# State-space layer with causal convolution plus top-2 mixture of experts

A Trainium2 kernel in raw Bass, and a series of changes to it. Each change is traced through the code, then its result is given.

The kernel runs three phases over 64 tiles of 128 tokens, with `U` kept in SBUF between them and `partial` in DRAM. In `phase1` the vector and GPSIMD engines normalise each tile, the tensor engine transposes it and multiplies it with the projection, router, shared and expert weights, and the vector engine sums gated expert outputs into `acc`, while the front of the next tile is interleaved. The sync engine stores each `acc` slot to `partial`. `phase2` builds impulse responses by doubling matrix powers and applies them as Toeplitz matmuls with a carried state; `phase3` projects the result and adds `partial`. Within a phase, order between engines comes from counting semaphores; most slots are chosen by `q`.

## The inputs

The reference program's inputs, by name, type and shape:

~~~text
L0_attn_x: float32 [8, 1024, 256]
L0_attn_norm_w: float32 [256]
L0_attn_Win: float32 [256, 512]
L0_attn_b_in: float32 [512]
L0_attn_conv_w: float32 [512, 1, 4]
L0_attn_conv_b: float32 [512]
L0_attn_A: float32 [512, 16, 16]
L0_attn_Bm: float32 [512, 16, 1]
L0_attn_Cm: float32 [512, 1, 16]
L0_attn_Wout: float32 [512, 256]
L0_attn_b_out: float32 [256]
L0_ffn_centroids: float32 [16, 256]
L0_ffn_expert_biases: float32 [16]
L0_ffn_Wr: float32 [16, 256, 256]
L0_ffn_br: float32 [16, 256]
L0_ffn_Ws: float32 [2, 256, 256]
L0_ffn_bs: float32 [2, 256]
~~~

## The kernel

This version passes the check below.

~~~python
import numpy as np
import concourse.bass as bass
from concourse import mybir
from contextlib import ExitStack
F32 = mybir.dt.float32
U32 = mybir.dt.uint32
ALU = mybir.AluOpType
ACT = mybir.ActivationFunctionType
AX = mybir.AxisListType
P = 128
BATCH, SEQ, D = 8, 1024, 256
DIN, NST, TAPS = 512, 16, 4
NE, NSH, TOPK = 16, 2, 2
NTOK = BATCH * SEQ
NT = NTOK // P
NCH = SEQ // P
KD = D // P
KI = DIN // P
CG = P // NST
NG = DIN // CG
GB = 4
NB = NG // GB
CB = CG * GB
HALO = TAPS - 1
PAIRS = NE // 2
LEVELS = 7
TROWS = 2 * P - 1
def wait_apart(eng, sem, value, passed):
    eng.wait_ge(sem, value)
    eng.sem_inc(passed, 1)
def phase1(nc, t, U, partial):
    ctx = ExitStack()
    with ctx:
        def sb(name, shape, dt=F32):
            return ctx.enter_context(nc.sbuf_tensor(name, shape, dt))
        def pb(name, shape, dt=F32):
            return ctx.enter_context(nc.psum_tensor(name, shape, dt))
        def sem(name):
            return ctx.enter_context(nc.semaphore(name))
        W = sb("W", [P, KD, NE * D])
        WS = sb("WS", [P, KD, D])
        WSraw = sb("WSraw", [P, KD, NSH, D])
        WIN = sb("WIN", [P, KD, DIN])
        CT = sb("CT", [P, KD, NE])
        normw = sb("normw", [P, KD])
        bin_ = sb("bin_", [P, KI])
        convw = sb("convw", [P, KI, TAPS])
        convb = sb("convb", [P, KI])
        ebias = sb("ebias", [P, NE])
        BR = sb("BR", [NE + 1, D])
        brow = sb("brow", [1, NSH + 1, D])
        ident = sb("ident", [P, P])
        iota = sb("iota", [P, NE])
        keep = sb("keep", [P, NT])
        mhalf = sb("mhalf", [P, 1])
        epsln = sb("epsln", [P, 1])
        epsrms = sb("epsrms", [P, 1])
        X = sb("X", [P, 2, D])
        bn = sb("bn", [P, 2, 6])
        mv = sb("mv", [P, 2, 2])
        veps = sb("veps", [P, 2])
        rstd = sb("rstd", [P, 2])
        msq = sb("msq", [P, 2])
        msqe = sb("msqe", [P, 2])
        rrms = sb("rrms", [P, 2])
        XH = sb("XH", [P, 2, 2, D])
        XT = sb("XT", [P, 2, 2 * KD, P])
        acc = sb("acc", [P, 2, D])
        uT = sb("uT", [P, 2, KI, HALO + P])
        vT = sb("vT", [P, KI, P])
        sc = sb("sc", [P, NE])
        scm = sb("scm", [P, NE])
        smax = sb("smax", [P, 1])
        ex = sb("ex", [P, NE])
        esum = sb("esum", [P, 1])
        rsum = sb("rsum", [P, 1])
        pr = sb("pr", [P, NE])
        top8 = sb("top8", [P, 8])
        idx8 = sb("idx8", [P, 8], U32)
        idxf = sb("idxf", [P, 8])
        gate1 = sb("gate1", [P, NE])
        gate2 = sb("gate2", [P, NE])
        gate = sb("gate", [P, 2, NE + 1])
        gT = sb("gT", [NE + 1, P])
        psX = pb("psX", [P, 2 * KD, P])
        psU = pb("psU", [P, KI, P])
        psV = pb("psV", [P, KI, P])
        psG = pb("psG", [P, 512])
        psS = pb("psS", [P, 512])
        psF = [pb(f"psF{n}", [P, 2, D]) for n in range(2)]
        s_passed = sem("p1_waits_passed")
        s_const = sem("p1_const_loaded")
        s_w = sem("p1_weights_loaded")
        s_wr = sem("p1_expert_weights_loaded")
        s_prep = sem("p1_weights_prepared")
        s_x = [sem(f"p1_x_loaded{q}") for q in range(2)]
        s_bn = sem("p1_bn_stats")
        s_mv = sem("p1_mean_var")
        s_pool = sem("p1_pool_steps")
        s_rstd = sem("p1_rstd")
        s_rrms = sem("p1_rrms")
        s_xn = sem("p1_xn")
        s_h = sem("p1_h")
        s_r0 = sem("p1_residual")
        s_psX = sem("p1_transposed")
        s_XT = sem("p1_XT")
        s_psU = sem("p1_projected")
        s_u = sem("p1_u")
        s_conv = sem("p1_conv_steps")
        s_halo = sem("p1_halo")
        s_psV = sem("p1_v_transposed")
        s_U = sem("p1_U_written")
        s_psG = sem("p1_scores")
        s_gs = sem("p1_gate_steps")
        s_scm = sem("p1_scores_shifted")
        s_ex = sem("p1_exp")
        s_gate = sem("p1_gate")
        s_gTps = sem("p1_gate_transposed")
        s_gT = sem("p1_gT")
        s_psS = sem("p1_shared")
        s_psF = sem("p1_expert_pair")
        s_free = sem("p1_expert_bank_free")
        s_acc = sem("p1_accumulated")
        s_st = [sem(f"p1_partial_stored{q}") for q in range(2)]
        NCONST = 11
        GSTEPS = 8
        xs, rs = t["x"], partial
        block = ctx.enter_context(nc.Block())
        @block.sync
        def _(sp):
            for dst, src in ((CT[:], t["cT"]), (normw[:], t["normw"]), (bin_[:], t["b_in"]),
                             (convw[:], t["conv_w"]), (convb[:], t["conv_b"]), (ebias[:], t["ebias"]),
                             (BR[1:NE + 1, :], t["br"]), (brow[:, 0:NSH, :], t["bs"]),
                             (brow[:, NSH, :], t["b_out"]), (ident[:], t["ident"]), (iota[:], t["iota"])):
                sp.dma_start(dst, src).then_inc(s_const, 16)
            def load(i, n, q, steady):
                if steady:
                    wait_apart(sp, s_r0, i - 1, s_passed)
                sp.dma_start(X[:, q, :], xs[bass.ts(i, P), :]).then_inc(s_x[q], 16)
            def store(i, q):
                wait_apart(sp, s_acc, (NE + 1) * (i + 1), s_passed)
                sp.dma_start(rs[bass.ts(i, P), :], acc[:, q, :]).then_inc(s_st[q], 16)
            load(0, 0, 0, False)
            sp.dma_start(WIN[:], t["win"]).then_inc(s_w, 16)
            sp.dma_start(WSraw[:], t["ws"]).then_inc(s_w, 16)
            sp.dma_start(keep[:], t["keep"]).then_inc(s_w, 16)
            load(1, 0, 1, False)
            for e in range(4):
                n = NE * D // 4
                sp.dma_start(W[:, :, e * n:(e + 1) * n], t["wr"][:, :, e * n:(e + 1) * n]).then_inc(s_wr, 16)
            with sp.Fori(0, NT // 2 - 1) as p:
                for q in range(2):
                    load(2 * p + 2 + q, p + 1, q, True)
                    store(2 * p + q, q)
            for q in range(2):
                store(NT - 2 + q, q)
            for q in range(2):
                sp.wait_ge(s_st[q], 16 * (NT // 2))
        @block.gpsimd
        def _(pool):
            nc.gpsimd.memset(epsln[:], 1e-5)
            nc.gpsimd.memset(epsrms[:], 1e-6)
            nc.gpsimd.memset(mhalf[:], -0.5).then_inc(s_pool, 1)
            pool.wait_ge(s_pool, 1)
            def stats(i, q):
                pool.wait_ge(s_mv, i + 1)
                if not isinstance(i, int) or i >= 2:
                    pool.wait_ge(s_h, i - 1)
                nc.gpsimd.tensor_tensor(veps[:, q:q + 1], mv[:, q, 1:2], epsln[:], ALU.add).then_inc(s_pool, 1)
                pool.wait_ge(s_pool, 4 * i + 2)
                nc.gpsimd.tensor_tensor(rstd[:, q:q + 1], veps[:, q:q + 1], mhalf[:], ALU.pow).then_inc(s_rstd, 1)
                pool.wait_ge(s_rstd, i + 1)
                nc.gpsimd.tensor_tensor(msq[:, q:q + 1], rstd[:, q:q + 1], rstd[:, q:q + 1], ALU.mult).then_inc(s_pool, 1)
                pool.wait_ge(s_pool, 4 * i + 3)
                nc.gpsimd.tensor_tensor(msqe[:, q:q + 1], msq[:, q:q + 1], mv[:, q, 1:2], ALU.mult).then_inc(s_pool, 1)
                pool.wait_ge(s_pool, 4 * i + 4)
                nc.gpsimd.tensor_tensor(veps[:, q:q + 1], msqe[:, q:q + 1], epsrms[:], ALU.add).then_inc(s_pool, 1)
                pool.wait_ge(s_pool, 4 * i + 5)
                nc.gpsimd.tensor_tensor(rrms[:, q:q + 1], veps[:, q:q + 1], mhalf[:], ALU.pow).then_inc(s_rrms, 1)
            stats(0, 0)
            stats(1, 1)
            with pool.Fori(1, NT // 2) as p:
                stats(2 * p, 0)
                stats(2 * p + 1, 1)
        @block.scalar
        def _(act):
            act.wait_ge(s_const, 16 * NCONST)
            def front(i, q):
                act.wait_ge(s_psX, i + 1)
                nc.scalar.activation(XT[:, q, :, :], psX[:], ACT.Copy).then_inc(s_XT, 1)
                act.wait_ge(s_psU, i + 1)
                act.wait_ge(s_halo, i + 1)
                for j in range(KI):
                    last = nc.scalar.activation(uT[:, q, j, HALO:HALO + P], psU[:, j, :], ACT.Identity,
                                                bias=bin_[:, j:j + 1])
                last.then_inc(s_u, 1)
                act.wait_ge(s_scm, i + 1)
                nc.scalar.activation(ex[:], scm[:], ACT.Exp, accum_out=esum[:]).then_inc(s_ex, 1)
                act.wait_ge(s_psV, i + 1)
                nc.scalar.activation(U[:, i, :], psV[:].rearrange("p a b -> p (a b)"), ACT.Copy).then_inc(s_U, 1)
                act.wait_ge(s_gTps, i + 1)
                nc.scalar.activation(gT[:], psG[0:NE + 1, 0:P], ACT.Copy).then_inc(s_gT, 1)
            front(0, 0)
            front(1, 1)
            with act.Fori(1, NT // 2) as p:
                front(2 * p, 0)
                front(2 * p + 1, 1)
        @block.tensor
        def _(pe):
            pe.wait_ge(s_const, 16 * NCONST)
            pe.wait_ge(s_prep, 1)
            def transposes(i, q):
                pe.wait_ge(s_h, i + 1)
                pe.wait_ge(s_XT, i)
                for j in range(2 * KD):
                    last = nc.tensor.transpose(psX[:, j, :], XH[:, q, j // KD, (j % KD) * P:(j % KD + 1) * P],
                                               ident[:])
                last.then_inc(s_psX, 1)
            def project(i, q):
                pe.wait_ge(s_XT, i + 1)
                pe.wait_ge(s_u, i)
                for j in range(KI):
                    for k in range(KD):
                        last = nc.tensor.matmul(psU[:, j, :], WIN[:, k, j * P:(j + 1) * P], XT[:, q, KD + k, :],
                                                start=(k == 0), stop=(k == KD - 1))
                last.then_inc(s_psU, 1)
                pe.wait_ge(s_gT, i)
                for k in range(KD):
                    last = nc.tensor.matmul(psG[:, 0:NE], XT[:, q, k, :], CT[:, k, :],
                                            start=(k == 0), stop=(k == KD - 1))
                last.then_inc(s_psG, 1)
            def turn(i, q):
                pe.wait_ge(s_conv, 16 * (i + 1))
                pe.wait_ge(s_U, i)
                for j in range(KI):
                    last = nc.tensor.transpose(psV[:, j, :], vT[:, j, :], ident[:])
                last.then_inc(s_psV, 1)
                pe.wait_ge(s_gate, i + 1)
                nc.tensor.transpose(psG[0:NE + 1, 0:P], gate[:, q, :], ident[:]).then_inc(s_gTps, 1)
            def pair(i, q, e):
                pe.wait_ge(s_free, PAIRS * i + e + 1)
                for k in range(KD):
                    last = nc.tensor.matmul(psF[e % 2][:].rearrange("p a b -> p (a b)"), XT[:, q, k, :],
                                            W[:, k, e * 2 * D:(e + 1) * 2 * D], start=(k == 0), stop=(k == KD - 1))
                last.then_inc(s_psF, 1)
            def shared(i, q):
                pe.wait_ge(s_acc, (NE + 1) * i)
                pe.wait_ge(s_gT, i + 1)
                for k in range(KD):
                    nc.tensor.matmul(psS[:, 0:D], XT[:, q, k, :], WS[:, k, :], start=(k == 0), stop=False)
                nc.tensor.matmul(psS[:, 0:D], gT[:], BR[:], start=False, stop=True).then_inc(s_psS, 1)
            def main(i, q, nxt):
                shared(i, q)
                for e in range(PAIRS):
                    pair(i, q, e)
                    if nxt is not None and e == 0:
                        transposes(*nxt)
                    if nxt is not None and e == 2:
                        project(*nxt)
                    if nxt is not None and e == PAIRS - 2:
                        turn(*nxt)
            transposes(0, 0)
            project(0, 0)
            turn(0, 0)
            pe.wait_ge(s_wr, 16 * 4)
            with pe.Fori(0, NT // 2 - 1) as p:
                main(2 * p, 0, (2 * p + 1, 1))
                main(2 * p + 1, 1, (2 * p + 2, 0))
            main(NT - 2, 0, (NT - 1, 1))
            main(NT - 1, 1, None)
        @block.vector
        def _(dve):
            dve.wait_ge(s_const, 16 * NCONST)
            dve.wait_ge(s_w, 16 * 3)
            nc.vector.tensor_tensor(brow[:, 0, :], brow[:, 0, :], brow[:, 1, :], ALU.add).then_inc(s_gs, 1)
            for k in range(KD):
                nc.vector.tensor_scalar(WIN[:, k, :], WIN[:, k, :], normw[:, k:k + 1], None, ALU.mult)
            nc.vector.tensor_tensor(WS[:], WSraw[:, :, 0, :], WSraw[:, :, 1, :], ALU.add).then_inc(s_gs, 1)
            nc.vector.memset(uT[:, 0, :, 0:HALO], 0.0).then_inc(s_halo, 1)
            dve.wait_ge(s_gs, 2)
            nc.vector.tensor_scalar(WS[:], WS[:], 1.0 / NSH, None, ALU.mult)
            nc.vector.scalar_tensor_tensor(BR[0:1, :], brow[:, 0, :], 1.0 / NSH, brow[:, NSH, :],
                                           ALU.mult, ALU.add)
            nc.vector.memset(gate[:, :, 0:1], 1.0).then_inc(s_prep, 1)
            dve.sem_inc(s_free, 2)
            def norm(i, q, n):
                dve.wait_ge(s_x[q], 16 * n)
                nc.vector.bn_stats(bn[:, q, :], X[:, q, :]).then_inc(s_bn, 1)
                wait_apart(dve, s_bn, i + 1, s_passed)
                nc.vector.bn_aggr(mv[:, q, :], bn[:, q, :]).then_inc(s_mv, 1)
            def apply(i, q):
                dve.wait_ge(s_mv, i + 1)
                dve.wait_ge(s_rstd, i + 1)
                nc.vector.tensor_scalar(XH[:, q, 0, :], X[:, q, :], mv[:, q, 0:1], rstd[:, q:q + 1],
                                        ALU.subtract, ALU.mult).then_inc(s_xn, 1)
                dve.wait_ge(s_xn, i + 1)
                dve.wait_ge(s_rrms, i + 1)
                nc.vector.tensor_scalar(XH[:, q, 1, :], XH[:, q, 0, :], rrms[:, q:q + 1], None,
                                        ALU.mult).then_inc(s_h, 1)
            def residual(i, q):
                dve.wait_ge(s_st[q], 16 * ((i - q) // 2) if isinstance(i, int) else 8 * (i - q))
                nc.vector.scalar_tensor_tensor(acc[:, q, :], XH[:, q, 0, :], 2.0, X[:, q, :],
                                               ALU.mult, ALU.add).then_inc(s_r0, 1)
            def scores(i, q):
                b = GSTEPS * i + 2
                dve.wait_ge(s_psG, i + 1)
                nc.vector.tensor_tensor(sc[:], psG[:, 0:NE], ebias[:], ALU.add).then_inc(s_gs, 1)
                dve.wait_ge(s_gs, b + 1)
                nc.vector.reduce_max(smax[:], sc[:], AX.X).then_inc(s_gs, 1)
                dve.wait_ge(s_gs, b + 2)
                nc.vector.tensor_scalar(scm[:], sc[:], smax[:], None, ALU.subtract).then_inc(s_scm, 1)
            def gates(i, q):
                b = GSTEPS * i + 4
                dve.wait_ge(s_ex, i + 1)
                nc.vector.reciprocal(rsum[:], esum[:]).then_inc(s_gs, 1)
                dve.wait_ge(s_gs, b + 1)
                nc.vector.tensor_scalar(pr[:], ex[:], rsum[:], None, ALU.mult).then_inc(s_gs, 1)
                wait_apart(dve, s_gs, b + 2, s_passed)
                nc.vector.max(top8[:], pr[:]).then_inc(s_gs, 1)
                wait_apart(dve, s_gs, b + 3, s_passed)
                nc.vector.max_index(idx8[:], top8[:], pr[:]).then_inc(s_gs, 1)
                dve.wait_ge(s_gs, b + 4)
                nc.vector.tensor_copy(idxf[:], idx8[:]).then_inc(s_gs, 1)
                dve.wait_ge(s_gs, b + 5)
                nc.vector.scalar_tensor_tensor(gate1[:], iota[:], idxf[:, 0:1], pr[:], ALU.is_equal, ALU.mult)
                nc.vector.scalar_tensor_tensor(gate2[:], iota[:], idxf[:, 1:2], pr[:], ALU.is_equal,
                                               ALU.mult).then_inc(s_gs, 1)
                dve.wait_ge(s_gs, b + 6)
                nc.vector.tensor_tensor(gate[:, q, 1:NE + 1], gate1[:], gate2[:], ALU.add).then_inc(s_gate, 1)
            def conv(i, q, nxt_halo):
                dve.wait_ge(s_u, i + 1)
                if not isinstance(i, int) or i >= 1:
                    dve.wait_ge(s_psV, i)
                for k in range(TAPS):
                    for j in range(KI):
                        src, w = uT[:, q, j, k:k + P], convw[:, j, k:k + 1]
                        if k == 0:
                            op = nc.vector.tensor_scalar(vT[:, j, :], src, w, convb[:, j:j + 1], ALU.mult, ALU.add)
                        else:
                            dve.wait_ge(s_conv, 16 * i + 4 * (k - 1) + j + 1)
                            op = nc.vector.scalar_tensor_tensor(vT[:, j, :], src, w, vT[:, j, :], ALU.mult, ALU.add)
                        op.then_inc(s_conv, 1)
                if nxt_halo is not None:
                    nc.vector.tensor_scalar(uT[:, 1 - q, :, 0:HALO], uT[:, q, :, P:P + HALO],
                                            keep[:, nxt_halo], None, ALU.mult).then_inc(s_halo, 1)
            def experts(i, q, pairs):
                for e in pairs:
                    dve.wait_ge(s_psF, PAIRS * i + e + 1)
                    for a in range(2):
                        n = (NE + 1) * i + 2 * e + a + 1
                        dve.wait_ge(s_acc, n)
                        op = nc.vector.scalar_tensor_tensor(
                            acc[:, q, :], psF[e % 2][:, a, :], gate[:, q, 1 + 2 * e + a:2 + 2 * e + a],
                            acc[:, q, :], ALU.mult, ALU.add).then_inc(s_acc, 1)
                    dve.wait_ge(s_acc, n + 1)
                    dve.sem_inc(s_free, 1)
            def main(i, q, nxt):
                if nxt is not None:
                    ni, nq, n = nxt
                    norm(ni, nq, n)
                dve.wait_ge(s_psS, i + 1)
                dve.wait_ge(s_r0, i + 1)
                nc.vector.tensor_tensor(acc[:, q, :], psS[:, 0:D], acc[:, q, :], ALU.add).then_inc(s_acc, 1)
                if nxt is not None:
                    apply(ni, nq)
                experts(i, q, (0, 1))
                if nxt is not None:
                    residual(ni, nq)
                experts(i, q, (2, 3))
                if nxt is not None:
                    scores(ni, nq)
                experts(i, q, (4,))
                if nxt is not None:
                    gates(ni, nq)
                experts(i, q, (5,))
                if nxt is not None:
                    conv(ni, nq, None if isinstance(ni, int) and ni == NT - 1 else
                         (slice(ni + 1, ni + 2) if isinstance(ni, int) else bass.ds(ni + 1, 1)))
                experts(i, q, (6, 7))
            norm(0, 0, 1)
            apply(0, 0)
            residual(0, 0)
            scores(0, 0)
            gates(0, 0)
            conv(0, 0, slice(1, 2))
            with dve.Fori(0, NT // 2 - 1) as p:
                main(2 * p, 0, (2 * p + 1, 1, p + 1))
                main(2 * p + 1, 1, (2 * p + 2, 0, p + 2))
            main(NT - 2, 0, (NT - 1, 1, NT // 2))
            main(NT - 1, 1, None)
def phase2(nc, t, U, table):
    ctx = ExitStack()
    with ctx:
        def sb(name, shape, dt=F32):
            return ctx.enter_context(nc.sbuf_tensor(name, shape, dt))
        def pb(name, shape, dt=F32):
            return ctx.enter_context(nc.psum_tensor(name, shape, dt))
        def sem(name):
            return ctx.enter_context(nc.semaphore(name))
        A1 = sb("A1", [P, NG, NST])
        A1T = sb("A1T", [P, NG, NST])
        Bv = sb("Bv", [P, NG])
        Cv = sb("Cv", [P, NG])
        own = sb("own", [P, CG])
        ident = sb("ident2", [P, P])
        zero = sb("zero", [NG, (P - 1) * CG])
        Dm = sb("Dm", [P, GB, P])
        DTm = sb("DTm", [P, GB, P])
        D128 = sb("D128", [P, 2, GB, P])
        XR = sb("XR", [P, GB, P + NST])
        YR = sb("YR", [P, 2, GB, P + 1 + NST])
        Bblk = sb("Bblk", [P, GB, CG])
        KT = sb("KT", [P, GB, CG])
        QG = sb("QG", [P, 2, GB, P])
        TO = sb("TO", [P, GB, P, CG])
        US = sb("US", [P, CB, NT])
        QS = sb("QS", [NT, GB, P])
        q0 = sb("q0", [P, GB, BATCH, NCH])
        H = sb("H", [P, GB, BATCH, NCH])
        HM = sb("HM", [P, 2, CG, NT])
        psA = pb("psA", [P, GB, P])
        psB = pb("psB", [P, GB, P])
        psK = pb("psK", [P, GB, P])
        psQ = pb("psQ", [NT, GB, P])
        psR = pb("psR", [P, GB, NT])
        psT = [pb(f"psT{n}", [P, CG, NT]) for n in range(2)]
        s_passed = sem("p2_waits_passed")
        s_c = sem("p2_const")
        s_zero = sem("p2_zero")
        s_tz = sem("p2_table_zeroed")
        s_init = sem("p2_block_start")
        s_initd = sem("p2_block_start_diagonal")
        s_y1 = sem("p2_first_step")
        s_y1c = sem("p2_first_step_copied")
        s_lev = sem("p2_level_done")
        s_cp = sem("p2_level_copied")
        s_dg = sem("p2_level_diagonal")
        s_dgt = sem("p2_level_diagonal_t")
        s_psK = sem("p2_impulse")
        s_KT = sem("p2_impulse_copied")
        s_kst = sem("p2_impulse_stored")
        s_qgp = sem("p2_qg_transposed")
        s_QG = sem("p2_QG")
        s_TO = sem("p2_toeplitz")
        s_US = sem("p2_US")
        s_psQ = sem("p2_state_input")
        s_QS = sem("p2_state_input_copied")
        s_qT = sem("p2_state_input_turned")
        s_q0 = sem("p2_q0")
        s_rec = sem("p2_recurrence")
        s_H = sem("p2_state")
        s_HM = sem("p2_state_spread")
        s_T = sem("p2_chunk_out")
        s_Uo = sem("p2_out_written")
        to_elem = CG
        block = ctx.enter_context(nc.Block())
        NCONST = 6
        @block.sync
        def _(sp):
            for dst, src in ((A1[:], t["A"]), (A1T[:], t["AT"]), (Bv[:], t["B"]), (Cv[:], t["C"]),
                             (own[:], t["own"]), (ident[:], t["ident"])):
                sp.dma_start(dst, src).then_inc(s_c, 16)
            sp.wait_ge(s_zero, 1)
            sp.dma_start(bass.AP(table, P * CG, [[TROWS * CG, NG], [1, (P - 1) * CG]]), zero[:]).then_inc(s_tz, 16)
            sp.wait_ge(s_tz, 16)
            def put(k):
                wait_apart(sp, s_KT, k + 1, s_passed)
                sp.dma_start(bass.AP(table, k * (GB * TROWS * CG), [[CG, P], [TROWS * CG, GB], [1, CG]]),
                             KT[:]).then_inc(s_kst, 16)
            def get(k):
                wait_apart(sp, s_kst, 16 * (k + 1), s_passed)
                wait_apart(sp, s_T, GB * k, s_passed)
                for j in range(GB):
                    sp.dma_start(TO[:, j, :, :], bass.AP(table, k * (GB * TROWS * CG) + j * TROWS * CG,
                                                         [[CG, P], [1, P * CG]])).then_inc(s_TO, 16)
            put(0)
            get(0)
            with sp.Fori(1, NB) as k:
                put(k)
                get(k)
            sp.wait_ge(s_TO, 16 * GB * NB)
        def spread(eng, out, compact, j):
            return eng.tensor_tensor(out[:, j, :].rearrange("p (c s) -> p c s", c=CG),
                                     compact.unsqueeze(1).to_broadcast([P, CG, NST]),
                                     own[:].unsqueeze(2).to_broadcast([P, CG, NST]), ALU.mult)
        @block.gpsimd
        def _(pool):
            nc.gpsimd.memset(zero[:], 0.0).then_inc(s_zero, 1)
            pool.wait_ge(s_c, 16 * NCONST)
            def prep(k):
                pool.wait_ge(s_lev, LEVELS * k)
                for j in range(GB):
                    last = spread(nc.gpsimd, DTm, A1T[:, k * GB + j, :], j)
                last.then_inc(s_initd, 1)
            def level(k, n):
                if n == LEVELS - 1:
                    return
                pool.wait_ge(s_cp, LEVELS * k + n + 1)
                for j in range(GB):
                    last = spread(nc.gpsimd, DTm, XR[:, j, P:P + NST], j)
                last.then_inc(s_dgt, 1)
            def gather(k):
                pool.wait_ge(s_psQ, k)
                pool.wait_ge(s_T, GB * k)
                src = U[:, :, bass.ds(k * CB, CB)] if not isinstance(k, int) else U[:, :, k * CB:(k + 1) * CB]
                nc.gpsimd.tensor_copy(US[:], src.rearrange("p n d -> p d n")).then_inc(s_US, 1)
            def mask(k, j):
                if not isinstance(k, int) or GB * k + j >= 2:
                    pool.wait_ge(s_T, GB * k + j - 1)
                nc.gpsimd.tensor_tensor(HM[:, j % 2, :, :],
                                        H[:, j, :, :].rearrange("p b c -> p (b c)").unsqueeze(1).to_broadcast([P, CG, NT]),
                                        own[:].unsqueeze(2).to_broadcast([P, CG, NT]), ALU.mult).then_inc(s_HM, 1)
            prep(0)
            for n in range(LEVELS):
                level(0, n)
            gather(0)
            def body(k, more):
                if more:
                    prep(k + 1)
                    for n in range(LEVELS):
                        level(k + 1, n)
                pool.wait_ge(s_H, NCH * (k + 1))
                for j in range(GB):
                    mask(k, j)
                if more:
                    gather(k + 1)
            body(0, True)
            with pool.Fori(1, NB - 1) as k:
                body(k, True)
            body(NB - 1, False)
        @block.tensor
        def _(pe):
            pe.wait_ge(s_c, 16 * NCONST)
            def first(k, q):
                pe.wait_ge(s_init, k + 1)
                pe.wait_ge(s_initd, k + 1)
                for j in range(GB):
                    last = nc.tensor.matmul(psB[:, j, 0:1], DTm[:, j, :], YR[:, q, j, P:P + 1], start=True, stop=True)
                last.then_inc(s_y1, 1)
            def level(k, q, n):
                m = 1 << n
                if n == 0:
                    pe.wait_ge(s_y1c, k + 1)
                else:
                    pe.wait_ge(s_dg, LEVELS * k + n)
                    pe.wait_ge(s_dgt, (LEVELS - 1) * k + n)
                for j in range(GB):
                    nc.tensor.matmul(psA[:, j, 0:m + NST], Dm[:, j, :], XR[:, j, P - m:P + NST], start=True, stop=True)
                for j in range(GB):
                    last = nc.tensor.matmul(psB[:, j, 0:m + 1 + NST],
                                            DTm[:, j, :], YR[:, q, j, P - m:P + 1 + NST], start=True, stop=True)
                last.then_inc(s_lev, 1)
            def finish(k, q):
                pe.wait_ge(s_cp, LEVELS * (k + 1))
                pe.wait_ge(s_QG, k)
                for j in range(GB):
                    last = nc.tensor.matmul(psK[:, j, 0:CG], YR[:, q, j, 1:P + 1], Bblk[:, j, :], start=True, stop=True)
                last.then_inc(s_psK, 1)
                pe.wait_ge(s_KT, k + 1)
                for j in range(GB):
                    last = nc.tensor.transpose(psK[:, j, :], XR[:, j, 0:P], ident[:])
                last.then_inc(s_qgp, 1)
            def state_input(k, q):
                pe.wait_ge(s_US, k + 1)
                pe.wait_ge(s_QG, k + 1)
                pe.wait_ge(s_QS, k)
                for c in range(CB):
                    j, e = c // CG, c % CG
                    last = nc.tensor.matmul(psQ[:, j, e * NST:(e + 1) * NST], US[:, c, :],
                                            QG[:, q, j, e * NST:(e + 1) * NST], start=True, stop=True)
                last.then_inc(s_psQ, 1)
                wait_apart(pe, s_QS, k + 1, s_passed)
                for j in range(GB):
                    last = nc.tensor.transpose(psR[:, j, :], QS[:, j, :], ident[0:NT, 0:NT])
                last.then_inc(s_qT, 1)
            def step(k, q, c):
                pe.wait_ge(s_H, NCH * k + c + 1)
                if c == 0:
                    pe.wait_ge(s_q0, k + 1)
                for j in range(GB):
                    last = nc.tensor.matmul(psR[:, j, 0:BATCH], D128[:, q, j, :], H[:, j, :, c], start=True, stop=True)
                last.then_inc(s_rec, 1)
            def outputs(k, q, j):
                n = GB * k + j
                if not isinstance(k, int) or n >= 2:
                    pe.wait_ge(s_Uo, n - 1)
                if j == 0:
                    pe.wait_ge(s_TO, 16 * GB * (k + 1))
                for e in range(CG):
                    nc.tensor.matmul(psT[j % 2][:, e, :], TO[:, j, :, e], US[:, j * CG + e, :],
                                     start=(e == 0), stop=False, skip_group_check=True)
                pe.wait_ge(s_HM, n + 1)
                nc.tensor.matmul(psT[j % 2][:].rearrange("p e n -> p (e n)"), YR[:, q, j, 0:P],
                                 HM[:, j % 2, :, :].rearrange("p e n -> p (e n)"),
                                 start=False, stop=True, skip_group_check=True).then_inc(s_T, 1)
            def body(k, q, more):
                if more:
                    first(k + 1, 1 - q)
                state_input(k, q)
                for c in range(LEVELS):
                    if more:
                        level(k + 1, 1 - q, c)
                    step(k, q, c)
                if more:
                    finish(k + 1, 1 - q)
                for j in range(GB):
                    outputs(k, q, j)
            first(0, 0)
            for n in range(LEVELS):
                level(0, 0, n)
            finish(0, 0)
            body(0, 0, True)
            with pe.Fori(0, NB // 2 - 1) as h:
                body(2 * h + 1, 1, True)
                body(2 * h + 2, 0, True)
            body(NB - 1, 1, False)
        @block.vector
        def _(dve):
            dve.wait_ge(s_c, 16 * NCONST)
            def start(k, q):
                g = slice(GB * k, GB * (k + 1)) if isinstance(k, int) else bass.ds(GB * k, GB)
                dve.wait_ge(s_qgp, k)
                if not isinstance(k, int) or k >= 2:
                    dve.wait_ge(s_T, GB * (k - 1))
                nc.vector.tensor_copy(XR[:, :, P - 1], Bv[:, g])
                nc.vector.tensor_copy(XR[:, :, P:P + NST], A1T[:, g, :])
                nc.vector.tensor_copy(YR[:, q, :, P], Cv[:, g])
                nc.vector.tensor_copy(YR[:, q, :, P + 1:P + 1 + NST], A1[:, g, :])
                for j in range(GB):
                    gj = GB * k + j
                    spread(nc.vector, Dm, A1[:, gj, :], j)
                    last = nc.vector.tensor_tensor(Bblk[:, j, :], own[:],
                                                   Bv[:, gj:gj + 1].to_broadcast([P, CG]) if isinstance(k, int)
                                                   else Bv[:, bass.ds(gj, 1)].to_broadcast([P, CG]), ALU.mult)
                last.then_inc(s_init, 1)
            def first(k, q):
                dve.wait_ge(s_y1, k + 1)
                nc.vector.tensor_copy(YR[:, q, :, P - 1], psB[:, :, 0]).then_inc(s_y1c, 1)
            def level(k, q, n):
                m = 1 << n
                dve.wait_ge(s_lev, LEVELS * k + n + 1)
                nc.vector.tensor_copy(XR[:, :, P - 2 * m:P - m], psA[:, :, 0:m])
                nc.vector.tensor_copy(XR[:, :, P:P + NST], psA[:, :, m:m + NST])
                nc.vector.tensor_copy(YR[:, q, :, P + 1:P + 1 + NST], psB[:, :, m + 1:m + 1 + NST])
                nc.vector.tensor_copy(YR[:, q, :, P - 2 * m:P - m], psB[:, :, 0:m]).then_inc(s_cp, 1)
                dve.wait_ge(s_cp, LEVELS * k + n + 1)
                for j in range(GB):
                    last = spread(nc.vector, Dm if n < LEVELS - 1 else D128[:, q, :, :],
                                  YR[:, q, j, P + 1:P + 1 + NST], j)
                last.then_inc(s_dg, 1)
            def seed(k, q):
                dve.wait_ge(s_q0, k + 1)
                nc.vector.tensor_copy(H[:, :, :, 1], q0[:, :, :, 0]).then_inc(s_H, 1)
            def step(k, q, c):
                dve.wait_ge(s_rec, LEVELS * k + c + 1)
                nc.vector.tensor_tensor(H[:, :, :, c + 1], psR[:, :, 0:BATCH], q0[:, :, :, c], ALU.add).then_inc(s_H, 1)
            start(0, 0)
            first(0, 0)
            for n in range(LEVELS):
                level(0, 0, n)
            def body(k, q, more):
                if more:
                    start(k + 1, 1 - q)
                    first(k + 1, 1 - q)
                dve.wait_ge(s_HM, GB * k)
                nc.vector.memset(H[:, :, :, 0], 0.0).then_inc(s_H, 1)
                for c in range(LEVELS):
                    if more:
                        level(k + 1, 1 - q, c)
                    step(k, q, c)
            body(0, 0, True)
            with dve.Fori(0, NB // 2 - 1) as h:
                body(2 * h + 1, 1, True)
                body(2 * h + 2, 0, True)
            body(NB - 1, 1, False)
        @block.scalar
        def _(act):
            def finish(k, q):
                act.wait_ge(s_psK, k + 1)
                act.wait_ge(s_kst, 16 * k)
                nc.scalar.activation(KT[:], psK[:, :, 0:CG], ACT.Copy).then_inc(s_KT, 1)
                act.wait_ge(s_qgp, k + 1)
                nc.scalar.activation(QG[:, q, :, :], psK[:], ACT.Copy).then_inc(s_QG, 1)
            def body(k, q, more):
                act.wait_ge(s_psQ, k + 1)
                nc.scalar.activation(QS[:], psQ[:], ACT.Copy).then_inc(s_QS, 1)
                act.wait_ge(s_qT, k + 1)
                nc.scalar.activation(q0[:].rearrange("p j b c -> p j (b c)"), psR[:], ACT.Copy).then_inc(s_q0, 1)
                if more:
                    finish(k + 1, 1 - q)
                for j in range(GB):
                    act.wait_ge(s_T, GB * k + j + 1)
                    d0 = CB * k + CG * j
                    dst = U[:, :, d0:d0 + CG] if isinstance(k, int) else U[:, :, bass.ds(d0, CG)]
                    nc.scalar.activation(dst.rearrange("p n e -> p e n"), psT[j % 2][:], ACT.Copy).then_inc(s_Uo, 1)
            finish(0, 0)
            body(0, 0, True)
            with act.Fori(0, NB // 2 - 1) as h:
                body(2 * h + 1, 1, True)
                body(2 * h + 2, 0, True)
            body(NB - 1, 1, False)
def phase3(nc, t, U, partial, out):
    ctx = ExitStack()
    with ctx:
        def sb(name, shape, dt=F32):
            return ctx.enter_context(nc.sbuf_tensor(name, shape, dt))
        def pb(name, shape, dt=F32):
            return ctx.enter_context(nc.psum_tensor(name, shape, dt))
        def sem(name):
            return ctx.enter_context(nc.semaphore(name))
        NBUF = 4
        WO = sb("WO", [P, KI, D])
        ident = sb("ident3", [P, P])
        Y = sb("Y", [P, 2, DIN])
        YT = sb("YT", [P, 2, KI, P])
        R = sb("R", [P, NBUF, D])
        O = sb("O", [P, NBUF, D])
        psY = [pb(f"psY{n}", [P, KI, P]) for n in range(2)]
        psO = [pb(f"psO{n}", [P, 512]) for n in range(2)]
        s_passed = sem("p3_waits_passed")
        s_c = sem("p3_const")
        s_Y = sem("p3_y_staged")
        s_psY = sem("p3_y_transposed")
        s_YT = sem("p3_YT")
        s_psO = sem("p3_projected")
        s_O = sem("p3_summed")
        s_R = [sem(f"p3_partial_loaded{n}") for n in range(NBUF)]
        s_out = [sem(f"p3_stored{n}") for n in range(NBUF)]
        block = ctx.enter_context(nc.Block())
        @block.sync
        def _(sp):
            sp.dma_start(WO[:], t["wout"]).then_inc(s_c, 16)
            sp.dma_start(ident[:], t["ident"]).then_inc(s_c, 16)
            sp.wait_ge(s_c, 32)
            for q in range(NBUF):
                sp.dma_start(R[:, q, :], partial[bass.ts(q, P), :]).then_inc(s_R[q], 16)
            with sp.Fori(1, NT // NBUF) as p:
                for q in range(NBUF):
                    i = NBUF * p + q
                    wait_apart(sp, s_O, i - NBUF + 1, s_passed)
                    sp.dma_start(R[:, q, :], partial[bass.ts(i, P), :]).then_inc(s_R[q], 16)
        @block.gpsimd
        def _(pool):
            def stage(i, q):
                if not isinstance(i, int) or i >= 2:
                    pool.wait_ge(s_psY, i - 1)
                nc.gpsimd.tensor_copy(Y[:, q, :], U[:, i, :]).then_inc(s_Y, 1)
            stage(0, 0)
            stage(1, 1)
            with pool.Fori(1, NT // 2) as p:
                stage(2 * p, 0)
                stage(2 * p + 1, 1)
        @block.tensor
        def _(pe):
            pe.wait_ge(s_c, 32)
            def turn(i, q):
                pe.wait_ge(s_Y, i + 1)
                if not isinstance(i, int) or i >= 2:
                    pe.wait_ge(s_YT, i - 1)
                for j in range(KI):
                    last = nc.tensor.transpose(psY[q][:, j, :], Y[:, q, j * P:(j + 1) * P], ident[:])
                last.then_inc(s_psY, 1)
            def project(i, q):
                pe.wait_ge(s_YT, i + 1)
                if not isinstance(i, int) or i >= 2:
                    pe.wait_ge(s_O, i - 1)
                for j in range(KI):
                    last = nc.tensor.matmul(psO[q][:, 0:D], YT[:, q, j, :], WO[:, j, :], start=(j == 0), stop=(j == KI - 1))
                last.then_inc(s_psO, 1)
            turn(0, 0)
            turn(1, 1)
            project(0, 0)
            with pe.Fori(1, NT // 2) as p:
                turn(2 * p, 0)
                project(2 * p - 1, 1)
                turn(2 * p + 1, 1)
                project(2 * p, 0)
            project(NT - 1, 1)
        @block.scalar
        def _(act):
            def copy(i, q):
                act.wait_ge(s_psY, i + 1)
                if not isinstance(i, int) or i >= 2:
                    act.wait_ge(s_psO, i - 1)
                nc.scalar.activation(YT[:, q, :, ::-1], psY[q][:], ACT.Copy).then_inc(s_YT, 1)
            def store(i, q):
                act.wait_ge(s_O, i + 1)
                act.dma_start(out[bass.ts(i, P), :], O[:, q, :]).then_inc(s_out[q], 16)
            copy(0, 0)
            copy(1, 1)
            copy(2, 0)
            copy(3, 1)
            with act.Fori(1, NT // NBUF) as p:
                for q in range(NBUF):
                    copy(NBUF * p + q, q % 2)
                    store(NBUF * p + q - NBUF, q)
            for q in range(NBUF):
                store(NT - NBUF + q, q)
            for q in range(NBUF):
                act.wait_ge(s_out[q], 16 * (NT // NBUF))
        @block.vector
        def _(dve):
            def add(i, q, n):
                dve.wait_ge(s_psO, i + 1)
                dve.wait_ge(s_R[q], 16 * n + 16)
                dve.wait_ge(s_out[q], 16 * n)
                nc.vector.tensor_tensor(O[:, q, :], psO[q % 2][:, 0:D], R[:, q, :], ALU.add).then_inc(s_O, 1)
            with dve.Fori(0, NT // NBUF) as p:
                for q in range(NBUF):
                    add(NBUF * p + q, q, p)
def program(nc, t, out):
    partial = nc.dram_tensor("partial", [NTOK, D], F32, kind="Internal")
    table = nc.dram_tensor("responses", [NG, TROWS, CG], F32, kind="Internal")
    with nc.sbuf_tensor("U", [P, NT, DIN], F32) as U:
        phase1(nc, t, U, partial)
        phase2(nc, t, U, table)
        phase3(nc, t, U, partial, out)
def kernel(L0_attn_x, L0_attn_norm_w, L0_attn_Win, L0_attn_b_in, L0_attn_conv_w, L0_attn_conv_b, L0_attn_A,
           L0_attn_Bm, L0_attn_Cm, L0_attn_Wout, L0_attn_b_out, L0_ffn_centroids, L0_ffn_expert_biases,
           L0_ffn_Wr, L0_ffn_br, L0_ffn_Ws, L0_ffn_bs):
    import concourse.bacc as bacc
    from concourse.bass_utils import run_bass_kernel_spmd
    def a(v):
        return np.asarray(v)
    def blocks(v, k):
        v = a(v)
        return v.reshape((k, P) + v.shape[1:]).swapaxes(0, 1)
    A = a(L0_attn_A)
    arrays = {
        "x": a(L0_attn_x).reshape(NTOK, D),
        "normw": blocks(L0_attn_norm_w, KD),
        "win": blocks(L0_attn_Win, KD),
        "b_in": blocks(L0_attn_b_in, KI),
        "conv_w": blocks(a(L0_attn_conv_w)[:, 0, :], KI),
        "conv_b": blocks(L0_attn_conv_b, KI),
        "A": A.reshape(NG, P, NST).transpose(1, 0, 2),
        "AT": A.transpose(0, 2, 1).reshape(NG, P, NST).transpose(1, 0, 2),
        "B": a(L0_attn_Bm).reshape(NG, P).T,
        "C": a(L0_attn_Cm).reshape(NG, P).T,
        "wout": blocks(L0_attn_Wout, KI),
        "b_out": a(L0_attn_b_out).reshape(1, D),
        "cT": blocks(a(L0_ffn_centroids).T, KD),
        "ebias": np.broadcast_to(a(L0_ffn_expert_biases)[None, :], (P, NE)),
        "wr": blocks(a(L0_ffn_Wr).transpose(2, 0, 1).reshape(D, NE * D), KD),
        "br": a(L0_ffn_br),
        "ws": blocks(a(L0_ffn_Ws).transpose(2, 0, 1), KD),
        "bs": a(L0_ffn_bs).reshape(1, NSH, D),
        "ident": np.eye(P, dtype=np.float32),
        "iota": np.tile(np.arange(NE, dtype=np.float32), (P, 1)),
        "keep": np.tile((np.arange(NT) % NCH != 0).astype(np.float32), (P, 1)),
        "own": (np.arange(P)[:, None] // NST == np.arange(CG)[None, :]).astype(np.float32),
    }
    nc = bacc.Bacc("TRN2", target_bir_lowering=False, num_devices=1)
    arrays = {f"in_{n}": np.ascontiguousarray(v) for n, v in arrays.items()}
    t = {n[3:]: nc.dram_tensor(n, v.shape, F32, kind="ExternalInput").ap() for n, v in arrays.items()}
    out = nc.dram_tensor("out_0", (NTOK, D), F32, kind="ExternalOutput").ap()
    program(nc, t, out)
    r = run_bass_kernel_spmd(nc, [arrays], core_ids=[0])
    return r.results[0]["out_0"].reshape(BATCH, SEQ, D)
~~~

## The check

Each version is built for the chip and then run in the instruction-level simulator with its race detector on. The run must end, and the outputs must be finite and agree with the reference within bounds. A version can fail by a data race (a PSUM bank conflict among them), a semaphore race, a deadlock, NaN or inf, wrong values, a read of memory that it has not written, or a refusal by the build. The simulator fills memory that was never written with NaN and refuses most reads of bytes that still belong to an earlier tile.

## Change 1, to the kernel above

~~~diff
--- before.py
+++ after.py
@@ -244,7 +244,6 @@
                                             W[:, k, e * 2 * D:(e + 1) * 2 * D], start=(k == 0), stop=(k == KD - 1))
                 last.then_inc(s_psF, 1)
             def shared(i, q):
-                pe.wait_ge(s_acc, (NE + 1) * i)
                 pe.wait_ge(s_gT, i + 1)
                 for k in range(KD):
                     nc.tensor.matmul(psS[:, 0:D], XT[:, q, k, :], WS[:, k, :], start=(k == 0), stop=False)
~~~

The change removes the wait on `s_acc` from `shared`, leaving the wait on `s_gT` as the only one ahead of its matmuls. Two things are to be checked: whether `s_gT` at `i + 1` implies that the vector engine has finished reading the previous tile's `psS`, and whether `s_free` alone keeps `pair` from overwriting a `psF` bank that is still being read.

For `i >= 1`, `s_gT` reaches `i + 1` when the scalar engine copies `psG` after `s_gTps`. The tensor engine raises `s_gTps` in `turn(i, q)` behind `pe.wait_ge(s_gate, i + 1)`. The vector engine raises `s_gate` in `gates`, which runs in `main` of tile `i - 1` after `experts(i, q, (4,))`. The add that reads `psS` raises `s_acc` to `17 * (i - 1) + 1`, and the first expert step of that tile waits for exactly this count before anything later is issued. So `s_gT` at `i + 1` proves that the read of `psS` is complete. Tile 0 has no earlier reader.

`s_free` starts at 2 and rises once per pair, after `dve.wait_ge(s_acc, n + 1)`; that value is `17 * i + 2 * e + 3`, the count after both reads of the bank. Pair number `m = 8 * i + e` waits for `m + 1`, so `m - 1` pairs are done, up to number `m - 2`. That pair is the last earlier user of bank `e % 2`, across tiles as well.

Verdict: it passes the check.

Result: the version passed the check.

## Change 2, to the kernel above

~~~diff
--- before.py
+++ after.py
@@ -155,7 +155,7 @@
             for q in range(2):
                 store(NT - 2 + q, q)
             for q in range(2):
-                sp.wait_ge(s_st[q], 16 * (NT // 2))
+                sp.wait_ge(s_st[q], 16 * (NT // 2 + 1))
         @block.gpsimd
         def _(pool):
             nc.gpsimd.memset(epsln[:], 1e-5)
@@ -803,9 +803,12 @@
             def add(i, q, n):
                 dve.wait_ge(s_psO, i + 1)
                 dve.wait_ge(s_R[q], 16 * n + 16)
-                dve.wait_ge(s_out[q], 16 * n)
+                if not isinstance(n, int):
+                    dve.wait_ge(s_out[q], 16 * n)
                 nc.vector.tensor_tensor(O[:, q, :], psO[q % 2][:, 0:D], R[:, q, :], ALU.add).then_inc(s_O, 1)
-            with dve.Fori(0, NT // NBUF) as p:
+            for q in range(NBUF):
+                add(q, q, 0)
+            with dve.Fori(1, NT // NBUF) as p:
                 for q in range(NBUF):
                     add(NBUF * p + q, q, p)
 def program(nc, t, out):
~~~

The change raises the final `s_st` threshold in the first phase by 16 and peels the first `NBUF` calls of `add` out of the last phase's loop, without their `s_out` wait. Two things are to be checked: whether the increments of each `s_st[q]` add up to `16 * (NT // 2 + 1)`, and whether the peeled calls write only slots of `O` that no store is reading.

`NT` is 64. Each `s_st[q]` is raised by `store`, 16 per call. The loop `sp.Fori(0, NT // 2 - 1)` has 31 trips with one store per slot, and the loop after it adds one more, so 32 stores bring the count to 512. The changed line waits for `16 * (NT // 2 + 1)`, which is 528.

The sync engine reaches that wait for `q` 0 after its last store has been issued, and 512 is all that can arrive. It stays there. Its six constant loads of `phase2`, which raise `s_c`, stand behind this wait, so the 96 that the tensor, GPSIMD and vector engines wait for in the second phase is never reached.

In the last phase, `O` has four slots and the peeled calls write slots 0 to 3 once each. The removed wait asked for `16 * 0`, which is always met. `store` reads a slot only after `s_O` counts its add, and the loop from 1 keeps the wait for `16 * p`. That place is sound, but execution never gets there.

Verdict: it deadlocks.

Result: the version deadlocked.

~~~text
DeadlockException: Deadlock detected!
simulate(): machine quiescent with 5 timeline(s) still parked — deadlock:
  The program has branches, so an instruction said to be still to come may never run.
  Core 0: SP is stuck at I-134 (EventSemaphore, just after kernel.py:142): p1_partial_stored0 (Sem134) is 512 and must be >= 528. Everything found on this core that adds to it has run; SP I-129 (DMACopy, kernel.py:142) is the last in program order.
  Core 0: ACT is stuck at I-1333 (EventSemaphore, just before kernel.py:681): barrier_Pool_Activation_PE_DVE_SP_release (Sem97) is 0 and must be >= 1. PL I-1342 (EventSemaphore, just before kernel.py:488) would add 4, but comes 1 instruction after I-1341, where PL is stuck; 2 more instructions would add to it.
[cut]
~~~

## Change 3, on top of change 1

~~~diff
--- before.py
+++ after.py
@@ -155,7 +155,7 @@
             for q in range(2):
                 store(NT - 2 + q, q)
             for q in range(2):
-                sp.wait_ge(s_st[q], 16 * (NT // 2))
+                sp.wait_ge(s_st[q], 16 * (NT // 2 + 1))
         @block.gpsimd
         def _(pool):
             nc.gpsimd.memset(epsln[:], 1e-5)
@@ -282,6 +282,8 @@
                                            ALU.mult, ALU.add)
             nc.vector.memset(gate[:, :, 0:1], 1.0).then_inc(s_prep, 1)
             dve.sem_inc(s_free, 2)
+            for q in range(2):
+                dve.sem_inc(s_st[q], 16)
             def norm(i, q, n):
                 dve.wait_ge(s_x[q], 16 * n)
                 nc.vector.bn_stats(bn[:, q, :], X[:, q, :]).then_inc(s_bn, 1)
@@ -297,7 +299,7 @@
                 nc.vector.tensor_scalar(XH[:, q, 1, :], XH[:, q, 0, :], rrms[:, q:q + 1], None,
                                         ALU.mult).then_inc(s_h, 1)
             def residual(i, q):
-                dve.wait_ge(s_st[q], 16 * ((i - q) // 2) if isinstance(i, int) else 8 * (i - q))
+                dve.wait_ge(s_st[q], 16 * ((i - q) // 2 + 1) if isinstance(i, int) else 8 * (i - q) + 16)
                 nc.vector.scalar_tensor_tensor(acc[:, q, :], XH[:, q, 0, :], 2.0, X[:, q, :],
                                                ALU.mult, ALU.add).then_inc(s_r0, 1)
             def scores(i, q):
~~~

The change has the vector engine add 16 to each `s_st[q]` at the start and raises the thresholds in `residual` and in the final wait by 16. Two things are to be checked: whether `residual` still waits for the store that last read `acc[:, q, :]`, and whether `s_st[q]` may take an engine's increment as well as those of the stores.

Slot `q` takes 16 from the vector engine and 16 per store. `residual` for tile `2 * p + 2` waits for `8 * (2 * p + 2) + 16`, the seed plus `p + 1` stores, the last being that of tile `2 * p`. For tile `2 * p + 1` it waits for `16 * p + 16`, the seed plus `p` stores. Tile 63 waits for 512, the seed plus 31. So the previous reader of `acc[:, q, :]` has always finished. The final wait of 528 is the seed plus all 32 stores.

On mixing the sources, `residual` for tiles 0 and 1 waits for 16 on its slot. No store of that slot can be issued before that tile's `s_acc` count, which follows `residual`, so the seed alone meets this wait and has landed before the first store. Later, each store of a slot is complete before the next `residual`, so two stores never share the count. The Trainium skill's page "DMA: Bandwidth & Descriptors" asks for zero at first DMA use, and the version departs from that rule; the same page has each DMA engine add 1, so a finished 16 only shifts the count, and every threshold includes it.

Verdict: it passes the check.

Result: the version passed the check.

## Change 4, to the kernel above

~~~diff
--- before.py
+++ after.py
@@ -283,6 +283,8 @@
                                            ALU.mult, ALU.add)
             nc.vector.memset(gate[:, :, 0:1], 1.0).then_inc(s_prep, 1)
             dve.sem_inc(s_free, 2)
+            for q in range(2):
+                dve.sem_inc(s_st[q], 16)
             def norm(i, q, n):
                 dve.wait_ge(s_x[q], 16 * n)
                 nc.vector.bn_stats(bn[:, q, :], X[:, q, :]).then_inc(s_bn, 1)
~~~

The change has the vector engine add 16 to each `s_st[q]` during setup and leaves every wait on these semaphores as printed. Two things are to be checked: whether `residual` overwrites `acc[:, q, :]` only after the store of its previous tile has finished, and whether the sync engine's final waits cover the last stores to `partial`.

`residual` for tile `2 * p + 2` writes `acc[:, 0, :]` after a wait for `8 * (i - q)`, which is `16 * (p + 1)`: one full count for each of the stores of tiles 0, 2, up to `2 * p`. The setup now adds 16 that belongs to no store. For tile 2 the threshold is 16, and the seed alone meets it.

The order of events follows. When `s_acc` reaches 17, the sync engine issues the store of tile 0, which reads `acc[:, 0, :]` and raises `s_st[0]` from 16 to 32. The vector engine goes on to `main` of tile 1, finishes its pairs 0 and 1, and reaches `residual` for tile 2. Its wait for 16 is already met, so it overwrites the slot with nothing ordering it after that read.

The final waits ask for 512. The seed plus 31 stores make 512, so the last store of each slot to `partial` is left uncovered, a second fault. The overwrite is met first, in the first trip of the loop.

Verdict: it fails with a data race.

Result: the version failed with a data race.

~~~text
RaceCondition: Single-core race (core 0)
WRITE(acc) without proper synchronization with prior op READ(acc) that updates p1_partial_stored0 to 32, but this WRITE only waited on p1_partial_stored0 >= 0. The prior op is SDMA packets on HWDGE queue of SP (qSPDynamicHW) engines 0,1,2,3,4,5,6,7,8,9,10,11,12,13,14,15 (#21 on engine 0).
Prior Instruction I-102 :  SP DMACopy out=[dt.float32@partial_set:R[SP_tmp_100][[256, 128], [1, 256]], R64[SP_bcreg1_lo:SP_bcreg1_hi]] in=[dt.float32@acc_set:[[512, 128], [1, 256]], R64[SP_bcreg1_lo:SP_bcreg1_hi]] queue=qSPDynamicHW mode=Copy oob_is_err=True cce_op=AluOpType.bypass single_packet=False ant_dge_precooked=True  update:S[p1_partial_stored0]+=16
[cut]
~~~
